# A change to a kernel

A Trainium2 kernel in raw Bass. Each change is traced through the code before it is run; then its result is given, and at the end why.

## The inputs

The reference program's inputs, by name, type and shape:

~~~text
L0_attn_x: float32 [4, 2048, 512]
L0_attn_log_tau: float32 [64]
L0_attn_log_dt: float32 []
L0_attn_mix: float32 [512, 64]
L0_attn_D: float32 [512]
L0_attn_norm1_w: float32 [512]
L0_attn_norm1_b: float32 [512]
L0_attn_norm2_w: float32 [512]
L0_attn_norm2_b: float32 [512]
L0_attn_fc1_w: float32 [2048, 512]
L0_attn_fc1_b: float32 [2048]
L0_attn_fc2_w: float32 [512, 2048]
L0_attn_fc2_b: float32 [512]
L0_ffn_w_freq_real: float32 [512, 512]
L0_ffn_w_freq_imag: float32 [512, 512]
L0_ffn_bias: float32 [512]
~~~

## The kernel

This version passes the check below. Parts that the changes do not touch are left out, as marked.

~~~python
from contextlib import ExitStack
import numpy as np
import concourse.bass as bass
from concourse import mybir
ALU = mybir.AluOpType
ACT = mybir.ActivationFunctionType
F32 = mybir.dt.float32
F16 = mybir.dt.float16
I32 = mybir.dt.int32
BF16 = mybir.dt.bfloat16
AX_X = mybir.AxisListType.X
AX_XY = mybir.AxisListType.XY
RMAX = bass.bass_isa.ReduceOp.max
# ... lines 14 to 17 left out
TILES = BATCH * TIME // P
PER_BATCH = TIME // P
GT = 4
GROUPS = TILES // GT
PAIRS = GROUPS // 2
# ... lines 23 to 25 left out
QUADS = GROUPS // 4
# ... lines 27 to 39 left out
def broadcast_rows(ap, n, parts=P):
    return bass.AP(tensor=ap.tensor, offset=0, ap=[[0, parts], [1, n]])
def build(nc, x, wr, wi, ffn_bias, fc1t, fc2t, fc1b, fc2b, n1w, n1b, n2w, n2b, dskip, mixt, log_tau, log_dt,
# ... lines 43 to 50 left out
    with ExitStack() as ctx:
# ... lines 52 to 68 left out
        beta1 = sb("beta1", [P, TILES], F32)
        mv = sb("mv", [P, 2, GT, 2], F32)
        bn = sb("bn", [P, 2, GT, 6], F32)
        va = sb("va", [P, 14, GT], F32)
# ... lines 73 to 79 left out
        ubias = sb("ubias", [P, 2, GT], F32)
# ... lines 81 to 172 left out
        def z3_bank(g, j):
            return bank((2 if is_last(g) else 4) + j % 2)
# ... lines 175 to 181 left out
        table_loaded = [sem(f"{n}_loaded") for n in ("real", "imag")]
# ... lines 183 to 200 left out
        x1_bn, x1_aggr, x1_var, x1_rstd = [sem(n) for n in ("x1_bn", "x1_aggr", "x1_var", "x1_rstd")]
        alpha_kept, u_coef = sem("alpha_kept"), sem("u_coef")
# ... lines 203 to 241 left out
        def each_group(eng, step):
# ... lines 243 to 247 left out
            step(GROUPS - 2, PAIRS - 1, 0)
            step(GROUPS - 1, PAIRS - 1, 1)
# ... lines 250 to 253 left out
        def is_first(g):
            return isinstance(g, int) and g == 0
        def in_drain(n):
            return isinstance(n, int) and n >= DRAIN
        def is_last(g):
            return isinstance(g, int) and g == GROUPS - 1
        def late_norm(n):
            return isinstance(n, int) and n >= LATE_NORM
        def pool_pairs(n):
            return isinstance(n, int) and n in POOL_PAIRS
        def u_words(n):
            return u_pairs[:, :, :, bass.ds(n, 1)]
        def dense_words(j):
            return pairs[j % 2].bitcast(F32).rearrange("p (b c o) -> p b c o", b=BLOCKS, o=1)
        def rows(dram, g):
            return dram[bass.ds(g * (GT * P), GT * P), :].rearrange("(j p) c -> p j c", j=GT)
        def each_tile(eng, slot):
# ... lines 271 to 279 left out
            for g in range(GROUPS - 4, GROUPS + LAG):
                step(g, g // 4, g % 4)
        X_RSTD, X_SHIFT = (1, 8), (2, 9)
        U_VARS, U_RSTDS = 3, (5, 10)
        DRAIN = TILES - 7
        LATE_NORM, POOL_PAIRS = TILES - 5, (TILES - 5, TILES - 3)
        class Tile:
            def __init__(self, g, quad, q, j, d):
# ... lines 288 to 292 left out
                self.real = not isinstance(g, int) or 0 <= self.g < GROUPS
        def at_least(eng, semaphore, value):
            if not (isinstance(value, int) and value <= 0):
# ... lines 296 to 308 left out
        def _(sp):
# ... lines 310 to 344 left out
            def copy_taps(i):
                some, size = COPIES // 4, OBLOCKS * TAPROWS * 2 * OC
                sp.dma_start(taps_dram[i * some:(i + 1) * some, :],
                             bass.AP(tensor=taps_one.tensor, offset=0, ap=[[0, some], [1, size]]))\
# ... lines 349 to 366 left out
            store(GROUPS - 4, QUADS - 1, 0)
            load(GROUPS - 4, QUADS - 1, 0)
            for i in range(4):
                copy_taps(i)
            for q in range(1, 4):
                store(GROUPS - 4 + q, QUADS - 1, q)
            def load_taps(o):
                copy, row, per = OBLOCKS * TAPROWS * 2 * OC, 2 * OC, P // 2 // COPIES
                for part, cols in ((0, P), (1, P // 2)):
                    dst = taps[part * (P // 2):(part + 1) * (P // 2), o % 4, P - cols:P, :, :]\
                        .rearrange("p t s c -> p (t s c)")
                    src = bass.AP(tensor=taps_dram.tensor, offset=(o * TAPROWS + P - 1) * row,
# ... lines 379 to 407 left out
            for o in range(4, OBLOCKS):
# ... lines 409 to 413 left out
                if o == HIGH_AT + 1:
                    sp.wait_ge(peak_stored, 16)
                    sp.dma_start(peak_rows, bass.AP(tensor=peak_dram.tensor, offset=0, ap=[[0, P], [1, 2 * P]]))\
# ... lines 417 to 441 left out
            def load_y(g):
                sp.dma_start(ybuf, y_dram[bass.ds(g * GT, GT), :, :].rearrange("j p c -> p j c"))\
# ... lines 444 to 465 left out
            def step(g, pair, par):
                if not is_last(g):
# ... lines 468 to 474 left out
                if not is_last(g):
# ... lines 476 to 483 left out
            for j in range(GT):
                turn_z3(GROUPS - 1, j)
# ... lines 486 to 492 left out
        def _(pool):
# ... lines 494 to 515 left out
            def x_power(g, q):
                pool.wait_ge(x_var, g + 1)
                at_least(pool, z_ready, 4 * (g - 1))
                power(va[:, X_RSTD[q % 2], :], va[:, 0, :], x_rstd)
# ... lines 520 to 542 left out
            def slot(g, quad, q, j):
                def weigh(between):
                    t = Tile(g, quad, q, j, -6)
                    if is_last(t.g):
# ... lines 547 to 549 left out
                    elif t.real and not in_drain(t.n):
# ... lines 551 to 558 left out
                def x1_power():
                    before = Tile(g, quad, q, j, -GT)
                    if j == 0 and before.real and not is_last(before.g):
# ... lines 562 to 565 left out
                        first = U_RSTDS[before.q % 2]
                        pool.tensor_tensor(va[:, first:first + 2, :].rearrange("p a j -> p (a j)"),
                                           va[:, U_VARS:U_VARS + 2, :].rearrange("p a j -> p (a j)"), mhalf[:, :],
                                           ALU.pow).then_inc(x1_rstd, 1)
                    tile = Tile(g, quad, q, j, -1)
                    if is_last(tile.g):
# ... lines 572 to 574 left out
                        first, at = U_RSTDS[tile.q % 2], slice(tile.j, tile.j + 1)
                        pool.tensor_tensor(va[:, first:first + 2, at], va[:, U_VARS:U_VARS + 2, at],
                                           mhalf[:, 0:2].unsqueeze(2), ALU.pow).then_inc(x1_rstd, 1)
                def pair_up():
                    t = Tile(g, quad, q, j, -8)
                    if t.real and pool_pairs(t.n):
# ... lines 581 to 583 left out
                draining = isinstance(g, int) and g >= GROUPS
                early = (g, j) if isinstance(g, int) else None
# ... lines 586 to 601 left out
                if j == 0 and after.real and not is_first(after.g):
# ... lines 603 to 619 left out
            def mix(o, i):
                pool.wait_ge(state_scanned, o + 1)
                pool.tensor_tensor(ring[:, i, :].rearrange("p (c t) -> p c t", c=OC),
                                   ring[:, i, :].rearrange("p (c t) -> p c t", c=OC),
                                   mix_s[:, bass.ds(o * OC, OC)].unsqueeze(2).to_broadcast([P, OC, TILES]),
# ... lines 625 to 628 left out
            def residual(g, par):
                pool.wait_ge(xm_var, g + 1)
                power(va[:, 1, :], va[:, 0, :], xm_rstd)
# ... lines 632 to 653 left out
            def step(g, pair, par):
# ... lines 655 to 659 left out
                if not is_last(g):
                    residual(g + 1, 1 - par)
                if not is_last(g):
                    pool.wait_ge(x2_var, g + 1)
                    power(va[:, 4, :], va[:, 3, :], x2_rstd)
            each_group(pool, step)
            for j in range(GT):
                pool.wait_ge(x2_var, GROUPS + j)
                pool.tensor_tensor(va[:, 4, j:j + 1], va[:, 3, j:j + 1], mhalf[:, 0:1], ALU.pow).then_inc(x2_rstd, 1)
                x2_biased(GROUPS - 1, j, 1)
        @block.scalar
        def _(act):
# ... lines 672 to 734 left out
            def pair_up(t):
                if isinstance(t.n, int) and t.n == 0:
# ... lines 737 to 742 left out
                if isinstance(t.n, int) and pool_pairs(t.n - 1):
# ... lines 744 to 746 left out
            def slot(g, quad, q, j):
                early = (g, j) if isinstance(g, int) else None
# ... lines 749 to 763 left out
                if t.real:
# ... lines 765 to 769 left out
                if t.real:
                    act.wait_ge(x_coef, t.g + 1)
                    at_least(act, zt_psum, t.n - 3)
                    act.activation(ring[:, t.j, :], xbuf[t.q][:, t.j, :], ACT.Identity,
                                   scale=va[:, X_RSTD[t.q % 2], t.j:t.j + 1],
                                   bias=va[:, X_SHIFT[t.q % 2], t.j:t.j + 1]).then_inc(z_ready, 1)
                t = Tile(g, quad, q, j, -8)
                if t.real:
                    pair_up(t)
                t = Tile(g, quad, q, j, -7)
                if t.real:
# ... lines 781 to 787 left out
                if t.real and t.j == (GT - 1 if is_last(t.g) else 0):
                    act.wait_ge(x1_rstd, t.g + (GT if is_last(t.g) else 1))
                    act.activation(alpha1[:, bass.ds(4 * t.g, GT)], va[:, U_RSTDS[t.q % 2], :], ACT.Copy)\
                       .then_inc(alpha_kept, 1)
                if t.real and not late_norm(t.n):
                    act.wait_ge(u_coef, t.g + 1)
                    at_least(act, u_low, t.n - 3)
                    if isinstance(t.n, int) and t.n == 0:
                        act.wait_ge(block_stored[0], 16)
                    act.activation(uring[:, t.j, :], xbuf[t.q][:, t.j, :], ACT.Identity,
                                   scale=va[:, U_RSTDS[t.q % 2] + 1, t.j:t.j + 1],
                                   bias=ubias[:, t.q % 2, t.j:t.j + 1]).then_inc(u_norm, 1)
                if isinstance(g, int) and (g, j) == (1, 0):
# ... lines 801 to 810 left out
            def stage_y(blk, o, i):
                act.wait_ge(y_psum, o + 1)
                stage = area(blk * REG, REG).rearrange("p (t c) -> p c t", c=BLK)
                act.activation(stage[:, bass.ds((o - blk * (BLK // OC)) * OC, OC), :],
                               bank(4 + i).rearrange("p (c t) -> p c t", c=OC), ACT.Copy, scale=scale(C_Y))\
                   .then_inc(y_staged, 1)
            def w2_high_part(h):
                act.activation(w2_sb[:, 0, bass.ds(h, 1), :], w2_full[:, bass.ds(h, 1), :], ACT.Copy,
# ... lines 819 to 840 left out
            def z2(g, j):
                act.wait_ge(xm_coef, g + 1)
                act.wait_ge(r_sum, 4 * g + j + 1)
                act.activation(ybuf[:, j, :], ybuf[:, j, :], ACT.Identity,
                               scale=va[:, 1, j:j + 1], bias=va[:, 2, j:j + 1]).then_inc(z2_ready, 1)
# ... lines 846 to 861 left out
            def z3_norm(g, par, j):
                if is_last(g) or j == 0:
# ... lines 864 to 866 left out
                act.activation(z3_parts[:, j % 2, 0, :], rbuf[par][:, j, :], ACT.Identity,
                               scale=va[:, 4, j:j + 1], bias=va[:, 5, j:j + 1]).then_inc(z3_high, 1)
# ... lines 869 to 873 left out
            def step(g, pair, par):
# ... lines 875 to 902 left out
                if not is_last(g):
                    z2_all(g + 1)
            each_group(act, step)
            for j in range(GT):
                z3_norm(GROUPS - 1, 1, j)
        @block.vector
        def _(dve):
# ... lines 910 to 917 left out
            def a_transposed(oc):
                dve.wait_ge(prep_a, A[f"at{oc}"])
                b = 4 * (oc % 2)
                for dst, first, psum_term, sign in ((at_re, first_sb[:, 2 * (oc % 2), :], bank(b + 1), 1),
                                                    (at_im, first_sb[:, 2 * (oc % 2) + 1, :], bank(b + 3), -1)):
                    rest = dst[:, oc, C - 1:HALF - 1:-1]
                    if sign > 0:
                        dve.tensor_tensor(dst[:, oc, 0:HALF], first, psum_term[:, 0:HALF], ALU.add)
                        dve.tensor_tensor(rest, first[:, 1:HALF - 1], psum_term[:, 1:HALF - 1], ALU.subtract)
                    else:
                        dve.tensor_tensor(dst[:, oc, 0:HALF], first, psum_term[:, 0:HALF], ALU.subtract)
                        ins = dve.scalar_tensor_tensor(out=rest, in0=psum_term[:, 1:HALF - 1], scalar=-1.0,
                                                       in1=first[:, 1:HALF - 1], op0=ALU.mult, op1=ALU.subtract)
# ... lines 931 to 989 left out
            def aggregate(chain, bn_done, aggr_done, g):
                dve.wait_ge(bn_done, g + 1)
                dve.sem_inc(gate, 1)
                for j in range(GT):
                    ins = dve.bn_aggr(mv[:, chain, j, :], bn[:, chain, j, :])
                ins.then_inc(aggr_done, 1)
            def variance(chain, aggr_done, var_done, var_out, g):
                dve.wait_ge(aggr_done, g + 1)
                dve.tensor_scalar(var_out, mv[:, chain, :, 1], EPS, None, ALU.add).then_inc(var_done, 1)
# ... lines 999 to 1005 left out
            def x_variance(g):
                at_least(dve, x_rstd, g)
                variance(0, x_aggr, x_var, va[:, 0, :], g)
            def x_shift(g, q):
                dve.wait_ge(x_rstd, g + 1)
                dve.scalar_tensor_tensor(out=va[:, X_SHIFT[q % 2], :], in0=mv[:, 0, :, 0], scalar=-1.0,
                                         in1=va[:, X_RSTD[q % 2], :], op0=ALU.mult, op1=ALU.mult).then_inc(x_coef, 1)
# ... lines 1013 to 1021 left out
                            steps_done += 1
                        dve.wait_ge(bias_parted, steps_done)
                        dve.tensor_copy(bias_parts[at, :], bias_rest[at, :]).then_inc(bias_parted, 1)
                        steps_done += 1
                assert steps_done == BIAS_STEPS - 1
            def scale_bias():
                dve.wait_ge(bias_parted, BIAS_STEPS - 1)
                dve.tensor_scalar(bias_parts, bias_parts, scale(C_B), None, ALU.mult).then_inc(bias_parted, 1)
            own("vecs")
            a_transposed(2)
            split_bias()
            dve.wait_ge(prep_pe, E["taps"])
            k_psum = psum[0:OBLOCKS, 6:8, :].rearrange("p h (c j) -> p j (h c)", j=P)
            k_out = taps_out.rearrange("p (j s c) -> p j s c", s=2, c=OC)
            k_scale = sc[0:OBLOCKS, S_K:S_K + 1]
            done(dve.tensor_scalar(k_out[:, :, 0, :], k_psum, k_scale, None, ALU.mult), "k_high")
            own("k_high")
            done(dve.scalar_tensor_tensor(out=k_out[:, :, 1, :], in0=k_psum, scalar=k_scale,
                                          in1=k_out[:, :, 0, :], op0=ALU.mult, op1=ALU.subtract), "k_low")
            done(dve.tensor_scalar(mix_s[:, :], mix_s[:, :], scale(C_MIX), None, ALU.mult), "mixw")
            dve.wait_ge(prep_a, A["sum3"])
            done(dve.tensor_tensor(peak_k[:, :], peak_k[:, :], colsb[:, HC:HC + KC], ALU.mult), "pkw")
            own("pkw")
            done(peak_of(4, peak_k[:, :]), "peaks1")
            a_transposed(3)
            dve.wait_ge(peaks_reduced, 2)
            exponents(1, peak_all[:, 4:5], 1)
            dve.tensor_scalar(scale(C_W1), bounds[:, 0:1], 2.0 ** -12, None, ALU.mult)
            done(dve.tensor_scalar(n2ws[:, :], colsb[:, HC:HC + KC], bounds[:, 4:5], 2.0 ** 12, ALU.mult, ALU.mult),
                 "scales1")
            x_stats(Tile(0, 0, 0, 0, 0), range(GT))
            aggregate(0, x_bn, x_aggr, 0)
            x_variance(0)
            def m_whole(i):
                dve.wait_ge(prep_a, A[f"m{i}"])
                odd = bank(M_BANKS[i] + 1)
                dve.tensor_tensor(m_full[:, i, 0:HALF], even_sb[:, i % 2, :], odd[:, 0:HALF], ALU.add)
                dve.tensor_tensor(m_full[:, i, C - 1:HALF - 1:-1], even_sb[:, i % 2, 1:HALF - 1],
                                  odd[:, 1:HALF - 1], ALU.subtract).then_inc(m_written, 1)
                dve.wait_ge(m_written, i + 1)
                done(peak_of(5 + i, m_full[:, i, :]), f"m{i}")
            W1_AT = {A11: (0, 0), A12: (1, 0), A22: (1, 1)}
            def w1_low(n, i):
                row, half = W1_AT[i]
                for k in range(2):
                    dve.wait_ge(w1_high_a, 2 * n + k + 1)
                    dve.scalar_tensor_tensor(out=split_block(i)[:, 1, k, :],
                                             in0=wfull1[:, 2 * row + k, half * HB:(half + 1) * HB],
                                             scalar=n2ws[:, 2 * row + k:2 * row + k + 1],
                                             in1=split_block(i)[:, 0, k, :],
                                             op0=ALU.mult, op1=ALU.subtract).then_inc(w1_low_a, 1)
            m_whole(0)
            x_shift(0, 0)
            w1_low(0, A11)
            m_whole(1)
            w1_low(1, A12)
            m_whole(2)
            w1_low(2, A22)
            m_whole(3)
            dve.wait_ge(peaks_reduced, 3)
            done(dve.tensor_reduce(bounds[:, 2:3], peak_all[:, 5:9], AX_X, ALU.max), "bound2")
            own("bound2")
            exponents(1, bounds[:, 2:3], 2)
            dve.tensor_scalar(scale(S_M), bounds[:, 4:5], 2.0 ** 14, None, ALU.mult)
            dve.tensor_scalar(scale(C_B), bounds[:, 4:5], 2.0 ** 14 * 2 * C, None, ALU.mult)
            done(dve.tensor_scalar(scale(C_M), bounds[:, 0:1], 2.0 ** -14 * 0.5 / C, None, ALU.mult), "scales2")
            own("scales2")
            m_flat = m_parts[:, :, :, :].rearrange("p s k n -> p s (k n)")
            m_src = m_full.rearrange("p k n -> p (k n)")
            done(dve.tensor_scalar(m_flat[:, 0, :], m_src, scale(S_M), None, ALU.mult), "mhigh")
            own("mhigh")
            done(dve.scalar_tensor_tensor(out=m_flat[:, 1, :], in0=m_src, scalar=scale(S_M), in1=m_flat[:, 0, :],
                                          op0=ALU.mult, op1=ALU.subtract), "mlow")
            def x1_variances(g):
                dve.wait_ge(x1_aggr, g + 1)
                at_least(dve, x1_rstd, g)
                dve.tensor_scalar(va[:, U_VARS, :], mv[:, 1, :, 1], EPS, None, ALU.add)
                dve.tensor_scalar(va[:, U_VARS + 1, :], mv[:, 1, :, 1], 1.0 + EPS, EPS * EPS, ALU.mult, ALU.add)\
                   .then_inc(x1_var, 1)
            def u_coefs(g, q):
# ... lines 1102 to 1112 stand in the diff
                dve.wait_ge(x1_rstd, t.g)
                at = slice(t.j, t.j + 1)
                dve.tensor_scalar(va[:, U_VARS, at], mv[:, 1, at, 1], EPS, None, ALU.add)
                dve.tensor_scalar(va[:, U_VARS + 1, at], mv[:, 1, at, 1], 1.0 + EPS, EPS * EPS, ALU.mult, ALU.add)\
                   .then_inc(x1_var, 1)
            def late_normed(t):
                if not (t.real and late_norm(t.n)):
                    return
                rstd, at = U_RSTDS[t.q % 2], slice(t.j, t.j + 1)
                if is_last(t.g):
                    dve.wait_ge(x1_rstd, t.g + t.j + 1)
                    dve.wait_ge(u_norm, 4 * (t.g - 1))
                    dve.scalar_tensor_tensor(out=ubias[:, t.q % 2, at], in0=mv[:, 1, at, 0], scalar=-1.0,
                                             in1=va[:, rstd + 1, at], op0=ALU.mult, op1=ALU.mult).then_inc(u_coef, 1)
                    dve.scalar_tensor_tensor(out=beta1[:, t.n:t.n + 1], in0=mv[:, 1, at, 0], scalar=-1.0,
                                             in1=va[:, rstd, at], op0=ALU.mult, op1=ALU.mult)
                    dve.wait_ge(u_coef, t.g + t.j + 1)
                dve.wait_ge(u_norm, t.n)
                dve.wait_ge(u_low, t.n - 3)
                dve.tensor_scalar(uring[:, t.j, :], xbuf[t.q][:, t.j, :], va[:, rstd + 1, at],
                                  ubias[:, t.q % 2, at], ALU.mult, ALU.add).then_inc(u_norm, 1)
            def zt_low_part(t):
                if t.real:
                    dve.wait_ge(zt_high, t.n + 1)
                    dve.tensor_tensor(zt[:, t.j % 2, 1, :, :].rearrange("p k t -> p (k t)"), bank(t.j % 2),
                                      zt[:, t.j % 2, 0, :, :].rearrange("p k t -> p (k t)"), ALU.subtract)\
                       .then_inc(zt_low, 1)
            def u_low_part(t):
                if t.real:
                    dve.wait_ge(u_high, t.n + 1)
                    dve.tensor_tensor(low_half(t.j), uring[:, t.j, :], high_half(t.j), ALU.subtract)\
                       .then_inc(u_low, 1)
            def drained(t):
                if t.real and in_drain(t.n):
                    if is_last(t.g):
                        dve.wait_ge(last_weighted, t.j + 1)
                    else:
                        dve.wait_ge(u_norm, t.n + 1)
                        dve.tensor_tensor(uring[:, t.j, :], uring[:, t.j, :], w1s[:, :], ALU.mult)\
                           .then_inc(drain_weighted, 1)
                        dve.wait_ge(drain_weighted, t.n - DRAIN + 1)
                    dve.tensor_tensor(uring[:, t.j, :], uring[:, t.j, :], b1s[:, :], ALU.add)\
                       .then_inc(u_drained, 1)
            def slot(g, quad, q, j):
                before, after, later = [Tile(g, quad, q, j, d) for d in (-GT, GT, 2 * GT)]
                t = Tile(g, quad, q, j, -1)
                if t.real:
                    dve.wait_ge(ffn_psum, t.n + 1)
                    dve.scalar_tensor_tensor(out=xbuf[t.q][:, t.j, :], in0=bank(2 + t.j % 2), scalar=scale(C_M),
                                             in1=xbuf[t.q][:, t.j, :], op0=ALU.mult, op1=ALU.add)\
                       .then_inc(x1_ready, 1)
                zt_low_part(Tile(g, quad, q, j, 1))
                if isinstance(g, int) and (g, j) == (-1, 3):
                    scale_bias()
                if t.real:
                    dve.wait_ge(x1_ready, t.n + 1)
# ... lines 1169 to 1175 stand in the diff
                split = Tile(g, quad, q, j, -7)
                if j == 0:
                    following = after.real and not is_first(after.g)
                    if before.real and not is_last(before.g):
                        aggregate(1, x1_bn, x1_aggr, before.g)
                        x1_variances(before.g)
                    if following:
                        x_stats(after, [2, 3])
                        aggregate(0, x_bn, x_aggr, after.g)
                    drained(Tile(g, quad, q, j, -6))
                    u_low_part(split)
                    if following:
                        x_variance(after.g)
                elif j == 1:
                    if before.real and not is_last(before.g):
                        u_coefs(before.g, before.q)
                    if after.real and not is_first(after.g):
                        x_shift(after.g, after.q)
                    drained(Tile(g, quad, q, j, -6))
                    u_low_part(split)
                else:
                    drained(Tile(g, quad, q, j, -6))
# ... lines 1198 to 1203 stand in the diff
            dve.wait_ge(alpha_kept, GROUPS)
            dve.memset(firsts, 0.0).then_inc(state_zero, 1)
            def scan(o, i):
                dve.wait_ge(state_psum, o + 1)
                at_least(dve, state_low, o - 3)
                dve.tensor_tensor_scan(ring[:, i, :], carry[:, :], bank(i), 0.0, ALU.mult, ALU.add)\
                   .then_inc(state_scanned, 1)
            def low_part(o, i):
                dve.wait_ge(state_high, o + 1)
                src = ring[:, i, :].rearrange("p (c t) -> p c t", t=PER_BATCH)[NST:P, :, 0:PER_BATCH - 1]
                dst = state_parts[:, i % 2, :].rearrange("p (c t) -> p c t", t=PER_BATCH)[NST:P, :, 1:PER_BATCH]
                dve.tensor_tensor(dst, src, dst, ALU.subtract).then_inc(state_low, 1)
            def w2_peak(h):
                if h % 2 == 0:
                    dve.wait_ge(w2_raw[h // 2], 16)
                dve.tensor_reduce(w2_peak_cols[:, bass.ds(h, 1)], w2_full[:, bass.ds(h, 1), :], AX_XY, ALU.max,
                                  apply_absolute_value=True).then_inc(w2_peaks, 1)
            def w2_all_peaks():
                dve.wait_ge(w2_peaks, HC + 1)
                peak_of(9, w2_peak_cols)
                done(peak_of(10, b1p[:, :]), "peaks3")
            def w2_scales():
                dve.wait_ge(peak_spread, 16)
                done(dve.tensor_reduce(bounds[:, 2:4], peak_rows.rearrange("p (q n) -> p n q", n=2), AX_X, ALU.max),
                     "both3")
                own("both3")
                done(dve.scalar_tensor_tensor(out=bounds[:, 3:4], in0=peak_all[:, 4:5], scalar=float(C),
                                              in1=bounds[:, 3:4], op0=ALU.mult, op1=ALU.add), "bound3")
                own("bound3")
                exponents(2, bounds[:, 2:4], 3)
                dve.tensor_scalar(scale(S_W2), bounds[:, 4:5], 2.0 ** 14, None, ALU.mult)
                dve.tensor_scalar(scale(S_H), bounds[:, 5:6], 2.0 ** 14, None, ALU.mult)
                done(dve.tensor_scalar(scale(C_2), bounds[:, 0:1], bounds[:, 1:2], 2.0 ** -28, ALU.mult,
                                       ALU.mult), "scales3")
                own("scales3")
            def w2_low_part(h):
                dve.wait_ge(w2_high, h + 1)
                dve.scalar_tensor_tensor(out=w2_sb[:, 1, bass.ds(h, 1), :], in0=w2_full[:, bass.ds(h, 1), :],
                                         scalar=scale(S_W2), in1=w2_sb[:, 0, bass.ds(h, 1), :],
                                         op0=ALU.mult, op1=ALU.subtract).then_inc(w2_low, 1)
            def quad_of_eights(q, first=False):
                for i in range(4):
                    scan(4 * q + i, i)
                    if not (first and i < 2):
                        low_part(4 * q + i - 2, (i - 2) % 4)
                    if isinstance(q, int) and PEAKS <= q < PEAKS + 4 and 4 * (q - PEAKS) + i >= 2:
                        w2_peak(4 * (q - PEAKS) + i - 2)
            quad_of_eights(0, first=True)
            with dve.Fori(1, PEAKS) as q:
                quad_of_eights(q)
            dve.wait_ge(b1n_loaded, 16)
            dve.tensor_tensor(b1p[:, :], b1n[:, :], colsb[:, 0:HC], ALU.add).then_inc(w2_peaks, 1)
            for q in range(PEAKS, PEAKS + 4):
                quad_of_eights(q)
            for o in range(4 * SPLIT, OBLOCKS):
                scan(o, o % 4)
                low_part(o - 2, (o - 2) % 4)
                if o == 4 * SPLIT:
                    w2_peak(HC - 2)
                    w2_peak(HC - 1)
                    w2_all_peaks()
                if o == LOW_AT - 1:
                    w2_scales()
                if 0 <= o - LOW_AT < HC:
                    if (o - LOW_AT) % 4 == 0:
                        dve.wait_ge(y_stored[4 + (o - LOW_AT) // 4], 32)
                    w2_low_part(o - LOW_AT)
            low_part(OBLOCKS - 2, 2)
            low_part(OBLOCKS - 1, 3)
            def mixed(g, j, pair, par):
                if is_first(g):
                    last = slice(C - BLK, C)
                    dve.scalar_tensor_tensor(out=ybuf[:, j, last], in0=rbuf[0][:, j, last], scalar=alpha1[:, j:j + 1],
                                             in1=area((BLOCKS - 1) * REG + j * BLK, BLK), op0=ALU.mult,
                                             op1=ALU.add).then_inc(xm_sum, 1)
                else:
                    if j == 0:
                        dve.wait_ge(yg_loaded, 16 * g)
                        dve.wait_ge(r_loaded[par], 16 * pair + 16 * par)
                    dve.scalar_tensor_tensor(out=ybuf[:, j, :], in0=rbuf[par][:, j, :],
                                             scalar=alpha1[:, bass.ds(4 * g + j, 1)], in1=ybuf[:, j, :],
# ... lines 1285 to 1287 left out
                if j == GT - 1:
                    ins.then_inc(xm_bn, 1)
                    aggregate(0, xm_bn, xm_aggr, g)
                    variance(0, xm_aggr, xm_var, va[:, 0, :], g)
            def mixed_shift(g):
# ... lines 1293 to 1295 left out
                dve.scalar_tensor_tensor(out=va[:, 2, :], in0=mv[:, 0, :, 0], scalar=-1.0, in1=va[:, 1, :],
                                         op0=ALU.mult, op1=ALU.mult).then_inc(xm_coef, 1)
            R_ORDER = (0, 2, 1, 3)
            def residual(g, j, par):
                dve.scalar_tensor_tensor(out=rbuf[par][:, j, :], in0=ybuf[:, j, :],
                                         scalar=beta1[:, bass.ds(4 * g + j, 1)], in1=rbuf[par][:, j, :],
                                         op0=ALU.add, op1=ALU.add).then_inc(r_sum, 1)
            def z2_mix(g, half):
                first, second = [ybuf[:, half + 2 * i, :].rearrange("p (n c) -> p n c", n=2) for i in range(2)]
# ... lines 1305 to 1308 left out
                dve.tensor_tensor(extra[:, 0, :], second[:, 1, :], second[:, 0, :], ALU.subtract)\
                   .then_inc(z2_mixed, 1)
                dve.wait_ge(z2_mixed, n + 1)
                dve.tensor_tensor(second[:, 0, :], second[:, 0, :], first[:, 0, :], ALU.subtract)\
                   .then_inc(z2_mixed, 1)
                dve.wait_ge(z2_mixed, n + 2)
                dve.tensor_tensor(extra[:, 1, :], second[:, 0, :], second[:, 1, :], ALU.subtract)\
                   .then_inc(z2_mixed, 1)
                dve.wait_ge(z2_mixed, n + 3)
                dve.tensor_tensor(extra[:, 2, :], first[:, 1, :], extra[:, 1, :], ALU.add).then_inc(z2_mixed, 1)
# ... lines 1319 to 1326 left out
            def z3_whole(g, j, par):
                if j >= 2 or not is_first(g):
                    dve.wait_ge(z3_low, 4 * g + j - 1 if j >= 2 else 4 * g)
                if is_last(g):
                    dve.wait_ge(c12_sum, HP * g + HP)
                dve.tensor_scalar(z3_bank(g, j), rbuf[par][:, j, :], va[:, 4, j:j + 1], va[:, 5, j:j + 1],
# ... lines 1333 to 1338 left out
            def x2_shift(g):
                dve.wait_ge(x2_rstd, g + 1)
                dve.scalar_tensor_tensor(out=va[:, 5, :], in0=mv[:, 1, :, 0], scalar=-1.0, in1=va[:, 4, :],
# ... lines 1342 to 1349 left out
            def x2(g, j, par):
# ... lines 1351 to 1357 left out
                if is_last(g):
                    ins.then_inc(x2_bn, 1)
                    dve.wait_ge(x2_bn, g + j + 1)
                    dve.bn_aggr(mv[:, 1, j, :], bn[:, 1, j, :]).then_inc(x2_aggr, 1)
                    dve.wait_ge(x2_aggr, g + j + 1)
                    dve.tensor_scalar(va[:, 3, j:j + 1], mv[:, 1, j, 1:2], EPS, None, ALU.add).then_inc(x2_var, 1)
                elif j == GT - 1:
                    ins.then_inc(x2_bn, 1)
                    aggregate(1, x2_bn, x2_aggr, g)
                    variance(1, x2_aggr, x2_var, va[:, 3, :], g)
            def last_x2_shift(j):
                g = GROUPS - 1
                dve.wait_ge(x2_rstd, g + j + 1)
                dve.scalar_tensor_tensor(out=va[:, 5, j:j + 1], in0=mv[:, 1, j, 0:1], scalar=-1.0,
                                         in1=va[:, 4, j:j + 1], op0=ALU.mult, op1=ALU.mult).then_inc(x2_coef, 1)
# ... lines 1373 to 1413 left out
            def last_z3(j):
                last_x2_shift(j)
                z3_whole(GROUPS - 1, j, 1)
                z3_split(GROUPS - 1, j)
            def step(g, pair, par):
# ... lines 1419 to 1440 left out
                if not is_last(g):
# ... lines 1442 to 1447 left out
                if is_last(g):
# ... lines 1449 to 1454 left out
                if is_last(g):
# ... lines 1456 to 1459 left out
                if is_last(g):
# ... lines 1461 to 1463 left out
            x3(GROUPS - 1, 0, 1)
            last_z3(3)
            for j in range(1, GT):
                x3(GROUPS - 1, j, 1)
        @block.tensor
        def _(pe):
# ... lines 1470 to 1533 left out
            def slot(g, quad, q, j):
                t = Tile(g, quad, q, j, 1)
                if t.real:
# ... lines 1537 to 1540 left out
                if isinstance(t.n, int) and t.n == 0:
                    pe.wait_ge(prep_v, V["mlow"])
                if t.real:
# ... lines 1544 to 1546 left out
                    ffn(bank(2 + t.j % 2), zt[:, t.j % 2, :, :, :], ffn_psum, bias=True,
                        wait_for_bias=isinstance(t.n, int) and t.n == 0)
                if isinstance(g, int) and g == 0 and j in (0, 1):
# ... lines 1550 to 1586 left out
            def second_ffn(g, j):
                pe.wait_ge(z3t_turned[j % 2], 16 * (2 * g + j // 2 + 1))
                if is_last(g) and j < 2:
# ... lines 1590 to 1672 left out
            for j in range(GT):
                second_ffn(GROUPS - 1, j)
# ... lines 1675 to 1702 left out
~~~

## The check

Each version is built for the chip and then run in the instruction-level simulator with its race detector on. The run must end, and the outputs must be finite and agree with the reference within bounds. A version can fail by a data race, a semaphore race, a deadlock, NaN or inf, wrong values, a read of memory that it has not written, or a refusal by the build. The simulator fills memory that was never written with NaN and refuses most reads of bytes that still belong to an earlier tile.

## Change 1, to the kernel above

~~~diff
--- before.py
+++ after.py
@@ -1102,11 +1102,13 @@
                 dve.wait_ge(x1_rstd, g + 1)
                 at_least(dve, u_norm, 4 * (g - 1))
                 rstd = U_RSTDS[q % 2]
-                dve.scalar_tensor_tensor(out=ubias[:, q % 2, :], in0=mv[:, 1, :, 0], scalar=-1.0,
-                                         in1=va[:, rstd + 1, :], op0=ALU.mult, op1=ALU.mult).then_inc(u_coef, 1)
-                dve.scalar_tensor_tensor(out=beta1[:, bass.ds(4 * g, GT)], in0=mv[:, 1, :, 0], scalar=-1.0,
-                                         in1=va[:, rstd, :], op0=ALU.mult, op1=ALU.mult)
+                first = dve.scalar_tensor_tensor(out=ubias[:, q % 2, :], in0=mv[:, 1, :, 0], scalar=-1.0,
+                                                 in1=va[:, rstd + 1, :], op0=ALU.mult, op1=ALU.mult)
+                second = dve.scalar_tensor_tensor(out=beta1[:, bass.ds(4 * g, GT)], in0=mv[:, 1, :, 0], scalar=-1.0,
+                                                  in1=va[:, rstd, :], op0=ALU.mult, op1=ALU.mult)
+                (second if isinstance(g, int) and g == GROUPS - 2 else first).then_inc(u_coef, 1)
             def tile_variances(t):
+                dve.wait_ge(u_coef, t.g)
                 dve.wait_ge(x1_bn, t.g + t.j + 1)
                 dve.bn_aggr(mv[:, 1, t.j, :], bn[:, 1, t.j, :]).then_inc(x1_aggr, 1)
                 dve.wait_ge(x1_aggr, t.g + t.j + 1)
@@ -1169,7 +1171,6 @@
                     ins = dve.bn_stats(bn[:, 1, t.j, :], xbuf[t.q][:, t.j, :])
                     if is_last(t.g):
                         ins.then_inc(x1_bn, 1)
-                        tile_variances(t)
                     elif t.j == GT - 1:
                         ins.then_inc(x1_bn, 1)
                 late_normed(Tile(g, quad, q, j, -5))
@@ -1198,6 +1199,8 @@
                     u_low_part(split)
                     if j == 3 and later.real:
                         x_stats(later, [0, 1])
+                if t.real and is_last(t.g):
+                    tile_variances(t)
             each_tile(dve, slot)
             firsts = state_parts[:, :, :].rearrange("p i (c t) -> p i c t", t=PER_BATCH)[:, :, :, 0:1]
             dve.wait_ge(u_paired, TILES)
~~~

### Trace

1. The diff, hunk by hunk.
 - `u_coefs`: the two `scalar_tensor_tensor` instructions keep their operands (`ubias`, `beta1`, `mv[:, 1, :, 0]`, `va`). The `u_coef` increment stays on the first, except for a static `g == GROUPS - 2`, where it goes on the second.
 - `tile_variances`: a new leading `dve.wait_ge(u_coef, t.g)`.
 - `slot`: the call leaves the spot after `bn_stats`.
 - `slot`: the call returns as the last statement, under `t.real and is_last(t.g)`. It touches `mv[:, 1, j]`, `bn[:, 1, j]`, `va` rows 3 and 4, `u_coef`, `x1_bn`, `x1_aggr`, `x1_rstd`, `x1_var`.

2. Increment counts. Each `u_coefs` call still gives exactly one `u_coef`, since one of `first` or `second` is chosen. Group g brings the count to g+1, so GROUPS-2 brings it to GROUPS-1. The last group's four come from `late_normed`, giving GROUPS to GROUPS+3. Its waits `t.g + t.j + 1` still match.

3. Is `g` a Python int when GROUPS-2 is handled? `each_tile` ends in `for g in range(GROUPS - 4, GROUPS + LAG)`. Slot (GROUPS-1, 1) has `before` four tiles back, in group GROUPS-2. The body of `Tile` is partly left out, but `is_last(before.g)` and `t.n:t.n + 1` already rely on static values in this tail. Even if the choice fell on `first`, the count would be the same.

4. Which slots call `tile_variances`? With d = -1, tile TILES-4 (j=0) is handled in slot TILES-3 = (GROUPS-1, 1); j=1 in (GROUPS-1, 2); j=2 in (GROUPS-1, 3); j=3 in (GROUPS, 0). `t` is not reassigned between; `split` is a separate name. The new `if` sits at the slot body's indentation, so all j branches reach it.

5. Can `wait_ge(u_coef, t.g)` block for ever? For t.j=0 it asks for GROUPS-1. The same slot's `elif j == 1` branch runs `u_coefs(GROUPS - 2)` first, as `before.real and not is_last(before.g)` holds. Its increment brings exactly GROUPS-1. In the old position, before that branch, this wait would have hung; the moved call closes it. For t.j=1,2,3 the value is already met.

6. What does the new order do to `mv`? Formerly `bn_aggr(mv[:, 1, 0, :])` of the last group came before `u_coefs(GROUPS - 2)` read `mv[:, 1, :, 0]`, so column 0 held the newer mean. Now the read comes first. Does anything order the read of `second` before the write of `bn_aggr`? The increment is on `second` and `tile_variances` waits for it, so the write waits for its completion. The read of `first` precedes it on the Vector queue, which the Trainium skill's PSUM page calls strict FIFO. FIFO alone does not promise completion, and that skill's Vector page warns that back-to-back instructions may see stale data. Here the printed text has `x1_variances`, where one increment on the second instruction stands for both outputs to Pool. The same engine completes its stream in order there, with equally sized [P, 4] operands.

7. Do consumers of `ubias` still see it? Scalar waits `u_coef >= t.g + 1`, GROUPS-1 for tiles TILES-8 to TILES-6. The increment now comes after the later `second`, so it comes no earlier than before. `ubias` slot is q%2 = 0 for GROUPS-2 and 1 for the last group, so the two do not alias. The `beta1` write is now covered by an increment too.

8. Data waits inside the moved call. `x1_bn >= t.g + t.j + 1`: groups 0 to GROUPS-2 gave GROUPS-1, then each last tile's `bn_stats` gives one in its own slot, ahead of the call. `x1_rstd >= t.g` is met by Pool's pow of GROUPS-2, and `u_coefs(GROUPS - 2)` has already waited for the same value. Hence `va` rows 3 and 4 are free of that pow. For j=1, Pool may read column 0 while Vector writes column 1: disjoint bytes. Pool writes rows 10, 11 for q=3, not rows 5, 6 that `second` reads.

9. Does delaying `x1_var` make a cycle? Newly ahead of it in slot s are `late_normed(s-5)`, `u_coefs`, `drained(s-6)`, `u_low_part(s-7)`. Pool's slot s waits for `x1_var` of tile s-1.
 - s = TILES-3: `u_coefs` needs `x1_rstd` GROUPS-1. Pool issues it in slot TILES-4 at j=0, before the tile wait.
 - `u_low_part(s-7)` needs `u_high` of tile s-7. Up to s = TILES-1, Pool weighs tile s-7 in its slot s-1, which waits at most for the tile s-2 variance, done in Vector's slot s-1; for s = TILES the tile is TILES-7, which `drained` weighs in Vector's slot TILES-1.
 - s = TILES-1: `drained(TILES-7)` waits for Scalar's `u_norm`, not for Pool's last-group pow.
 - s = TILES: `late_normed(TILES-5)` needs `u_norm >= TILES-5` and `u_low >= TILES-8`. Tile TILES-6 is normalised by Scalar from `u_coef` GROUPS-1 and `u_low >= TILES-9`. Vector's `u_low_part` in slot TILES-1 already reached TILES-7.
 - `last_weighted` is first needed for tile TILES-4 in slot TILES+2, after all four calls.

10. Other waits in Scalar and Pool. `alpha_kept` of the last group waits `x1_rstd >= GROUPS - 1 + GT` at t.j = 3, which comes after the four calls. `pool_pairs` tiles TILES-5 and TILES-3 are handled at d=-8, slots TILES+3 and TILES+5. Neither waits in a slot up to TILES. The exact Scalar waits in the omitted lines cannot be seen; no printed one reaches a last-group `x1_rstd` before slot TILES+3.

11. Do later readers get the last group's data in time? `late_normed` for tile TILES-4 runs in slot TILES+1, after the j=3 call in slot TILES. It waits `x1_rstd >= t.g + t.j + 1`, GROUPS for j=0, and reads `mv[:, 1, at, 0]` written in slot TILES-3. `bn[:, 1, j]` is not rewritten by `x_stats`, whose results are aggregated from chain 0, and no further `aggregate(1, ...)` follows until the second phase. At j=0 of slot (GROUPS, 0), `is_last(before.g)` suppresses it.

12. Weighing. The riskiest new access is `bn_aggr` into `mv[:, 1, 0, :]` after the reads in `u_coefs(GROUPS - 2)`; `dve.wait_ge(u_coef, t.g)`, with the increment on `second`, closes it. Counts agree, the wait is satisfied in the same slot, and values for group GROUPS-2 come nearer the reference. No new operand shape appears. The small remaining risk is a dependency in omitted Pool or Scalar lines; the version is expected to pass.

Verdict before the run: it passes the check (chance of passing: 93 in 100).

### Result

The version passed the check.

## Why change 1 passed

A near version failed with a data race:

~~~text
RaceCondition: Single-core race (core 0)
WRITE(mv) without proper synchronization with prior op READ(mv) which is DVE instruction #607, but this WRITE is only synchronized with DVE instructions through #605.
Prior Instruction I-5296 : DVE TensorScalarPtr out=[dt.float32@beta1_set+56:[[64, 128], [1, 4]]] in=[dt.float32@mv_set+8:[[16, 128], [2, 4]], -1, dt.float32@va_set+20:[[56, 128], [1, 4]]] op0=AluOpType.mult reverse0=False op1=AluOpType.mult reverse1=False apply_transpose=False is_tensor_scalar_addr=False is_scalar_tensor_tensor=True is_tensor_tensor_scan=False negate_second_output=False 
[cut]
~~~

From that version to this one:

~~~diff
--- before.py
+++ after.py
@@ -1103,9 +1103,11 @@
                 at_least(dve, u_norm, 4 * (g - 1))
                 rstd = U_RSTDS[q % 2]
-                dve.scalar_tensor_tensor(out=ubias[:, q % 2, :], in0=mv[:, 1, :, 0], scalar=-1.0,
-                                         in1=va[:, rstd + 1, :], op0=ALU.mult, op1=ALU.mult).then_inc(u_coef, 1)
-                dve.scalar_tensor_tensor(out=beta1[:, bass.ds(4 * g, GT)], in0=mv[:, 1, :, 0], scalar=-1.0,
-                                         in1=va[:, rstd, :], op0=ALU.mult, op1=ALU.mult)
+                first = dve.scalar_tensor_tensor(out=ubias[:, q % 2, :], in0=mv[:, 1, :, 0], scalar=-1.0,
+                                                 in1=va[:, rstd + 1, :], op0=ALU.mult, op1=ALU.mult)
+                second = dve.scalar_tensor_tensor(out=beta1[:, bass.ds(4 * g, GT)], in0=mv[:, 1, :, 0], scalar=-1.0,
+                                                  in1=va[:, rstd, :], op0=ALU.mult, op1=ALU.mult)
+                (second if isinstance(g, int) and g == GROUPS - 2 else first).then_inc(u_coef, 1)
             def tile_variances(t):
+                dve.wait_ge(u_coef, t.g)
                 dve.wait_ge(x1_bn, t.g + t.j + 1)
                 dve.bn_aggr(mv[:, 1, t.j, :], bn[:, 1, t.j, :]).then_inc(x1_aggr, 1)
~~~

The risky place is the handover of `mv[:, 1, :, 0]` from group GROUPS - 2 to the last group. In one Vector slot `u_coefs` reads all four columns twice, into `ubias` and `beta1`; then `tile_variances` overwrites column 0 with `dve.bn_aggr(mv[:, 1, t.j, :], ...)`.

The near version put `u_coef` on the `ubias` instruction and had no `dve.wait_ge(u_coef, t.g)`. Its message names the `beta1` read: `beta1_set+56` is 4 * 14, with row length 64, so g = 14 = GROUPS - 2; `va_set+20` is row 5 and `mv_set+8` is chain 1. The message as printed cuts off the writing instruction; it is taken to be that `bn_aggr`, the only write of `mv` in `tile_variances`, where the passing version adds its wait. It was "only synchronized with DVE instructions through #605", while the read is #607.

This version puts the increment for g = 14 on `second`, the `beta1` instruction, and the new wait asks for 15, which that increment supplies. The write therefore waits for the later reader, and the checker accepts that for the earlier one too. Either line alone would not do: a wait on an increment from `first` leaves `second` uncovered (not run).

The deciding rule comes from the message: program order on Vector does not order the write after the read, while a completed increment that is waited for does. The Vector page likewise says that DRAIN is no visibility fence, though its measured cases are read-after-write.

On a chip. No chip run of this version is shown, and a pass in the simulator leaves that open.

The trace in hindsight. The forecast was right. Step 6 decided it: it named the `bn_aggr` write after the `beta1` read and closed it by the increment on `second` and the wait. Step 5 showed that the wait is met in the same slot. Recounted with TILES = 64 and GROUPS = 16, the slots and counts hold. One detail of step 8 is false: `second` reads only `va` row 5, as the message's `va_set+20` with four elements shows, and row 6 is read by `first`. Pool writes rows 10 and 11 there, so the step's conclusion stands. The pass settles, for the checker, step 6's doubt whether the increment on `second` also covers `first`, which rested partly on `x1_variances`. It also settles the doubt of steps 10 and 12 about left-out Pool and Scalar waits: the run ended.

To carry over. When a Vector write is moved behind several Vector reads of the same bytes, check that it waits, directly or through another engine that has waited, for an increment carried by the last of those reads or by a later Vector compute instruction, or that an explicit drain stands between. Check too that this increment is issued before the wait.
